# A change to a kernel

A Trainium2 kernel in raw Bass. Each change is traced through the code before it is run; then its result is given, and at the end why.

## The inputs

The reference program's inputs, by name, type and shape:

~~~text
L0_attn_a_x: float32 [4, 1024, 128]
L0_attn_a_cantor_coords: float32 [256]
L0_attn_a_Wq: float32 [128, 128]
L0_attn_a_Wk: float32 [128, 128]
L0_attn_a_Wv: float32 [128, 128]
L0_attn_a_Wo: float32 [128, 128]
L0_attn_a_bo: float32 [128]
L0_attn_b_Wq: float32 [128, 128]
L0_attn_b_bq: float32 [128]
L0_attn_b_Wk: float32 [128, 128]
L0_attn_b_bk: float32 [128]
L0_attn_b_Wv: float32 [128, 128]
L0_attn_b_bv: float32 [128]
L0_attn_b_Wo: float32 [128, 128]
L0_attn_b_bo: float32 [128]
L0_ffn_gate_w: float32 [128, 8]
L0_ffn_w1: float32 [8, 128, 512]
L0_ffn_w2: float32 [8, 512, 128]
~~~

## The kernel

This version passes the check below. Parts that the changes do not touch are left out, as marked.

~~~python
from contextlib import ExitStack
import numpy as np
import concourse.bass as bass
from concourse import mybir
F32 = mybir.dt.float32
BF16 = mybir.dt.bfloat16
U16 = mybir.dt.uint16
U32 = mybir.dt.uint32
I32 = mybir.dt.int32
ALU = mybir.AluOpType
ACT = mybir.ActivationFunctionType
AX_X = mybir.AxisListType.X
# ... lines 13 to 17 left out
TB = S // P
# ... lines 19 to 31 left out
E, F = 8, 512
FC = F // P
U = 2
UT = TT // U
TOP = 2
ST = UT * TOP + E - 1
# ... lines 38 to 46 left out
TO = 4
NO = TB // TO
DEEP = 2 * TO
# ... lines 50 to 57 left out
def bf16_bits(a):
    return (np.ascontiguousarray(a, dtype=np.float32).view(np.uint32) >> 16).astype(np.uint16)
def constants():
    r = np.arange(P) % ROWS
    near, far = r[:, None], np.arange(KEYS_A)[None, :]
    windows = [np.where((far >= near + QH * half) & (far < near + QH * half + WIN), 0.0, MASKED) for half in range(2)]
    query_rows = np.tile(np.eye(QH), (J, G))
    add_a, add_b = np.zeros((P, KEYS_A)), np.zeros((P, P))
    shifts = np.zeros((P, TB, 2, G * QB))
    for j in range(J):
        add_a[j * ROWS:j * ROWS + 2] = 1
        add_b[j * ROWS:j * ROWS + 2] = 1
        for i, pos in enumerate(GLOBALS):
            add_b[j * ROWS + 2 + i, QB + i] = MASKED
            shifts[j * ROWS + 2 + i, pos // P, pos // QB % 2] = 1
        add_b[j * ROWS + 2 + NG, KEYS_B:] = MASKED
        shifts[j * ROWS + 2 + NG] = 1
    masks = np.concatenate([*windows, query_rows, add_a, add_b], axis=1)
    cols = np.zeros((P, 1), np.float32)
    heads = np.zeros((P, H), np.float32)
    heads[np.arange(P), 4 * ((np.arange(P) // D) % G) + np.arange(P) // ROWS] = 1
    stack = np.zeros((P, G), np.float32)
    stack[np.arange(P), (np.arange(P) // D) % G] = 1
    sums = np.broadcast_to(np.repeat(np.eye(G), D, axis=1).reshape(1, G * ROWS), (P, G * ROWS))
    before = (np.arange(P)[:, None] < np.arange(P)[None, :]).astype(np.float32)
    slot_tiles = np.tile(np.arange(ST, dtype=np.float32), (P, 1))
    experts = np.tile(np.arange(E, dtype=np.float32), (P, 1))
    table = np.concatenate([np.eye(P, dtype=np.float32), cols, heads, stack, experts, sums, before,
                            slot_tiles], axis=1)
    return bf16_bits(masks), bf16_bits(shifts.reshape(P, -1)), np.ascontiguousarray(table.astype(np.float32))
PAIRS = ((0, 1), (2, 3), (6, 7))
RIDE = "ride"
class Signal:
    def __init__(self, ctx, nc, name, events, by=1):
        self.sem = ctx.enter_context(nc.semaphore(name))
        self.value = {event: (i + 1) * by for i, event in enumerate(events)}
    def __getitem__(self, event):
        return self.value[event]
class Engine:
    def __init__(self, engine):
        self.engine, self.reached = engine, {}
    def wait_ge(self, signal, value):
        if self.reached.get(signal, 0) < value:
            self.engine.wait_ge(signal.sem, value)
            self.reached[signal] = value
def order(step):
    def prepare(l, b):
        return [*(("moments", "a", l, b, h) for h in range(2)), *(("norm", "a", l, b, h) for h in range(2)),
                *(("turn", l, b, c) for c in range(TB // 4)), ("edges", l, b)]
    def route(l, u):
        stages = []
        for b in range(u * B // U, (u + 1) * B // U):
            stages += [*(("moments", "f", l, b, h) for h in range(2)), *(("norm", "f", l, b, h) for h in range(2))]
        for c in range(UT // 4):
            stages += [("fturn", l, u, c), ("gates", l, u, c)]
        return [*stages, ("weigh", l, u), ("count", l, u), ("weights", l, u), ("tiles", l, u), ("slots", l, u),
                ("owners", l, u)]
    def combine(l, u):
        return [("fetch", l, u, t) for t in range(3)] + [("add", l, u, t) for t in range(UT)]
    ring = [0]
    def pairs():
        first, second = PAIRS[ring[0] % 3], PAIRS[(ring[0] + 1) % 3]
        ring[0] += 2
        return (*first, *second)
    def attention(l):
        n_tiles = B * TB
        beside = {}
        def plan(p, slot, *stages):
            beside.setdefault((p, slot), []).extend(stages)
        for b in range(B):
            at = b * TB
            if b:
                moments, norms, turns, (edges,) = [prepare(l, b)[i:j] for i, j in ((0, 2), (2, 4), (4, 6), (6, 7))]
                for i in range(2):
                    plan(at - 13 + i, "M", moments[i])
                    plan(at - 11 + i, "M", norms[i])
                    plan(at - 8 + i, "M", turns[i])
                plan(at - 7, "M", edges)
            plan(max(at - 9, -1), "M", ("bias", l, b))
            for h in range(2):
# ... lines 138 to 149 stand in the diff
                    plan(at + p, "V", ("gturn", l, b, c))
                plan(at + 6, "V", ("gout", l, b))
                plan(at + 7, "R", ("gback", l, b))
                plan(at + 7, "M", *(("patch", l, b, k) for k in range(NO)))
        if l:
            combined = combine(0, 1)
# ... lines 156 to 172 stand in the diff
        plan(p + 2, "M", ("slots", l, 0), ("scatter", l, 0))
        plan(p + 3, "M", ("owners", l, 0))
        assert all(len(stages) == 1 for (p, slot), stages in beside.items() if slot == "R")
        def beside_it(p, slot):
            for stage in beside.pop((p, slot), []):
                step(*stage, RIDE if slot == "R" else (5, 5))
        for p in range(-6, n_tiles + (1, 5)[l]):
            if 0 <= p + 1 < n_tiles:
                step("exps", l, (p + 1) // TB, (p + 1) % TB, pairs())
            beside_it(p, "E")
            if 0 <= p < n_tiles:
                step("values", l, p // TB, p % TB, None)
                beside_it(p, "R")
                step("sums", l, p // TB, p % TB, None)
            beside_it(p, "V")
            if 0 <= p + LEAD < n_tiles:
                at = (p + LEAD) // TB, (p + LEAD) % TB
                step("score", l, *at, pairs())
                if at[1] % TG == TG - 1:
                    step("rows", l, at[0], at[1] // TG, None)
            beside_it(p, "M")
        assert not beside
    def experts(l, early, late):
        step("load", l, 0, 0, None)
        if l == 0:
            step("fold", 1, (6, 7))
        n_tiles, at = U * ST, lambda m: (l, m // ST, m % ST)
        beside = [(early, 0, ST // 2), (late, ST + 4, ST - 8)]
        done = [0, 0]
        for m in range(n_tiles + 3):
            for i, (stages, start, within) in enumerate(beside):
                while done[i] < len(stages) and done[i] < len(stages) * (m - 1 - start) / within:
                    step(*stages[done[i]], (6, 7))
                    done[i] += 1
            if m < n_tiles:
                step("own_w1", *at(m), None)
            if 0 <= m - 1 < n_tiles:
                if (m - 1) % LOT == 0 and m - 1 + LOT < n_tiles:
                    step("load", l, (m - 1 + LOT) // ST, (m - 1 + LOT) % ST // LOT, None)
                step("xturn", *at(m - 1), None)
            if 0 <= m - 2 < n_tiles:
                step("first", *at(m - 2), None)
            if 0 <= m - 3 < n_tiles:
                step("second", *at(m - 3), None)
        assert done == [len(early), len(late)]
    for stage in prepare(0, 0):
        step(*stage, (6, 7))
    attention(0)
    experts(0, [*route(0, 1), ("scatter", 0, 1)], combine(0, 0) + prepare(1, 0))
    attention(1)
    experts(1, [*route(1, 1), ("scatter", 1, 1)], combine(1, 0))
    for stage in combine(1, 1):
        step(*stage, (6, 7))
def banks_of(kind, key, bks):
    if kind == "turn":
        return [bks[key[-1] % 2]]
    if kind in ("keys", "queries", "values_in", "output", "gscore"):
        return [5]
    if kind in ("score", "exps"):
        return list(bks)
    if kind == "sums":
        return [4]
    if kind == "count":
        return list(bks)
    if kind in ("gquery", "fturn", "fold", "gturn", "gout"):
        return [bks[0]]
    if kind == "gates":
        return [bks[1]]
    if kind == "xturn":
        return [(key[1] * ST + key[2]) % 2]
    if kind == "first":
        return [2 + (key[1] * ST + key[2]) % 2]
    if kind == "second":
        return [4 + (key[1] * ST + key[2]) % 2]
    return []
ROUTING = ("topf", "wdif", "hot", "both", "upto", "wsum", "wtop0", "wtop1", "rank1", "rank2", "tiles1", "tiles2",
           "tiles3", "tiles4", "tiles5", "rank3", "own0", "slot0", "own1", "slot1", "placed", "owner1", "owner2",
           "owner3", "owned")
def build(nc, x_in, w_a, bo_a, w_b, bo_b, b_cols_in, gate_w, w1, w2, masks_in, shifts_in, table_in, out):
    with ExitStack() as ctx:
# ... lines 253 to 270 left out
        gate = sb("gate", [P, E])
        w1_sb = sb("w1_sb", [P, E, F])
        w2_sb = sb("w2_sb", [P, E, FC, C])
        masks = sb("masks", [P, 5 * P], BF16)
        table = sb("table", [P, P + 1 + H + G + E + G * ROWS + P + ST])
# ... lines 276 to 291 left out
        logits = sb("logits", [P, UT, E])
# ... lines 293 to 299 left out
        hot = sb("hot", [P, TOP, UT, E])
        both = sb("both", [P, UT, E])
        whole = sb("whole", [P, UT, E])
        upto = sb("upto", [P, UT, E])
        rank = sb("rank", [P, UT, E])
        ones = sb("ones", [P, P])
        n_int = sb("n_int", [P, 2, E], U32)
        n_flt = sb("n_flt", [P, 3, E])
        hit = sb("hit", [P, UT, E])
        slot_f = sb("slot_f", [P, TOP, UT])
        slot = sb("slot", [P, U, TOP, UT], U32)
        passed = sb("passed", [1, ST, E])
        owner_f = sb("owner_f", [1, 2, ST])
        owner = sb("owner", [1, U, ST], I32)
        shared, at = pt[:].rearrange("p r j n -> p (r j n)"), 0
# ... lines 315 to 330 left out
        at = P + 1
        table_ap = []
        for n in (H, G, E, G * ROWS, P, ST):
            table_ap.append(table[:, at:at + n])
            at += n
        head_of, stack_of, iota_e, stack_sums, before, iota_s = table_ap
# ... lines 337 to 352 left out
            return pt[:, half, j, :].rearrange("p (h g q) -> p h g q", g=G, q=QH)
        def nth_tile(u, n):
            return u * ST + n
        def tile_at(m):
            return m // ST, m % ST
        def part_of(l, b, blk):
            return (2 * (l * B + b) + blk // HB) % RING
        def keys_of(l, blk):
            at = blk % HB * (QB, KEYS_B)[l]
            return blk // HB, slice(at, at + (KEYS_A, KEYS_B)[l])
        stages, nth, fills, riding = [], {}, [0] * 8, set()
        def note(kind, *rest):
            key, bks = rest[:-1], rest[-1]
            stages.append((kind, *key))
            if bks == RIDE:
                nth[kind, key, 0] = nth[kind, key, 1] = 4, fills[4]
                riding.add((kind, key))
                return
            for j, bk in enumerate(banks_of(kind, key, bks)):
                nth[kind, key, j] = bk, fills[bk]
                fills[bk] += 1
        order(note)
        def fill(kind, *key, j=0):
            return nth[kind, key, j]
        def rides(kind, *key):
            return ((kind, key) in riding, 2 * P if (kind, key) in riding else 0)
        def read_by(kind, *key):
            if (kind, key) in riding:
                return ridden, ridden[(kind, *key)]
            bk, n = fill(kind, *key, j=int(kind == "count"))
            return free[bk], n + 1
        def events(kind):
            return [s[1:] for s in stages if s[0] == kind]
        def signal(name, its_events, by=1):
            return Signal(ctx, nc, name, its_events, by)
        full = [signal(f"full{i}", range(fills[i])) for i in range(8)]
        free = [signal(f"free{i}", range(fills[i])) for i in range(8)]
        got_x = [signal(f"got_x{b}", [0], 16) for b in range(B)]
        got_table, got_cols, got_gate = signal("got_table", [0], 16), signal("got_cols", [0], 16), signal("got_gate", [0], 16)
        got_w = [signal(f"got_w_attn{l}", [0], 16) for l in range(2)]
        got_bo = [signal(f"got_bo{l}", [0], 16) for l in range(2)]
        got_w1, got_w2 = signal("got_w1", [0], 16), signal("got_w2", [0], 16)
        got_masks, got_shifts = signal("got_masks", [0], 16), signal("got_shifts", [0], 16)
        made = signal("made", ["ones", "zeros", "power", "edge"])
        blank = signal("blank", [0])
        zeroed = [signal(f"zeroed{u}", zero_parts, 16) for u in range(U)]
        measured = signal("measured", [(*key, what) for key in events("moments")
                                       for what in ("bn", "agg", "veps")[:2 + key[-1]]])
        scaled = signal("scaled", [key[:-1] for key in events("moments") if key[-1]])
        centred = signal("centred", [key[:-1] for key in events("norm") if key[-1] == 0])
        normed = signal("normed", [(*key[:-1], t) for key in events("norm") for t in range(4 * key[-1], 4 * key[-1] + 4)])
        norms = [key[:-1] for key in events("norm") if key[-1]]
        edged = signal("edged", events("edges"))
        negated = signal("negated", [(*key, what) for key in events("rows") for what in ("turned", "high", "low")])
        row_in = [signal(f"row_in{r}", [key for key in events("rows") if key[-1] % 2 == r], 128) for r in range(2)]
        biased = signal("biased", events("bias"))
        inverted = signal("inverted", events("sums"))
        patched = signal("patched", events("patch"))
        folded = signal("folded", ["columns"])
        gquery = signal("gquery", events("gquery"))
        gmax = signal("gmax", [(*key, what) for key in events("gmax") for what in ("max", "shift", "part")])
        gexp = signal("gexp", events("gmax"))
        gout_done = signal("gout_done", [(*key, what) for key in events("gback") for what in ("own", "all")])
        topped = signal("topped", [(*key, what) for key in events("gates") for what in ("top", "topi")])
        ridden = signal("ridden", [s for s in stages if (s[0], s[1:]) in riding and s[0] != "gback"])
        routing = signal("routing", [(*key, what) for key in events("weigh") for what in ROUTING])
        wexp_done = signal("wexp_done", events("weigh"))
        scattered = [signal(f"scattered{u}", [(l, u) for l in range(2)], 16 * UT * TOP) for u in range(U)]
        loaded = [signal(f"loaded{r}", [key for key in events("load") if (key[1] * LOTS + key[2]) % 2 == r], 16)
                  for r in range(2)]
        w1_in = signal("w1_in", events("own_w1"))
        stored = [signal(f"stored{r}", [(*key[:2], key[2] // LOT) for key in events("second")
                                        if key[2] % LOT == LOT - 1 and nth_tile(*key[1:]) // LOT % 2 == r], 16)
                  for r in range(2)]
        fetched = [signal(f"fetched{r}", [(l, u, t) for l in range(2) for u in range(U) for t in range(UT) if t % 4 == r],
                          16 * TOP) for r in range(4)]
        added = signal("added", [(*key, i) for key in events("add") for i in range(TOP)])
        written = signal("written", [(u, t) for u in range(U) for t in range(3, UT, 4)], 16)
        def every(parts):
            def step(kind, *rest):
# ... lines 433 to 445 stand in the diff
            return full[bk], n + 1
        def pt_read(l, b, t):
            if t >= 2:
                return values_read(l, b, t - 2)
            if b > 0:
                return values_read(l, b - 1, TB - 2 + t)
            if l > 0:
                bk, n = fill("second", 0, U - 1, ST - 1)
                return full[bk], n + 1
            return None
        def attention_before(l, b):
            return (l, b - 1) if b else (l - 1, B - 1) if l else None
        def group_before(l, b, u, back=1):
            at = (l * B + b) * NU + u - back
            return (at // NU // B, at // NU % B, at % NU) if at >= 0 else None
        def half_read(l, b, h):
            bk, n = fill("exps", l, b, h * TB // 2 + TB // 2 - 1, j=J - 1)
            return full[bk], n + 1
        block = ctx.enter_context(nc.Block())
        def sync_program(engine):
            sp = Engine(engine)
            nc.sync.dma_start(x[:, 0:TB, :], x_dram[0]).then_inc(got_x[0].sem, 16)
            nc.sync.dma_start(table[:], table_in).then_inc(got_table.sem, 16)
            nc.sync.dma_start(b_cols[:], b_cols_in).then_inc(got_cols.sem, 16)
            nc.sync.dma_start(w_attn[0][:], w_a.rearrange("m c e -> c m e")).then_inc(got_w[0].sem, 16)
            nc.sync.dma_start(masks[:].bitcast(U16), masks_in).then_inc(got_masks.sem, 16)
            nc.sync.dma_start(shifts[:].bitcast(U16), shifts_in).then_inc(got_shifts.sem, 16)
            for b in range(1, B):
                nc.sync.dma_start(x[:, b * TB:(b + 1) * TB, :], x_dram[b]).then_inc(got_x[b].sem, 16)
            def rows(l, b, u, bks):
                sp.wait_ge(negated, negated[l, b, u, "low"])
                sp.wait_ge(got_shifts, 16)
                before = attention_before(l, b)
                if before:
                    e_bk, e_n = fill("exps", *before, u * TG + TG - 1, j=J - 1)
                    sp.wait_ge(full[e_bk], e_n + 1)
                columns = slice(u * TG * BANK, (u + 1) * TG * BANK)
                for part in range(2):
                    strips = shifts[part:P:ROWS, columns].rearrange("j (r n) -> j r n", n=P)
                    for i in range(P // ROWS):
                        nc.sync.dma_start(strips[:, :, i * ROWS:(i + 1) * ROWS],
                                          neg[i * ROWS:(i + 1) * ROWS, u % 2, part, :]).then_inc(row_in[u % 2].sem, 16)
            def load(l, u, lot, bks):
                xs_tiles = xs_dram[u].rearrange("(n p) c -> p n c", p=P)
                nth = u * LOTS + lot
                sp.wait_ge(scattered[u], scattered[u][l, u])
                if nth < 2:
                    sp.wait_ge(*values_read(l, B - 1, TB - 1))
                else:
                    bk, n = fill("xturn", l, *tile_at((nth - 2) * LOT + LOT - 1))
                    sp.wait_ge(full[bk], n + 1)
                nc.sync.dma_start(xs[:, nth % 2, :, :], xs_tiles[:, lot * LOT:(lot + 1) * LOT, :]).then_inc(
                    loaded[nth % 2].sem, 16)
            def second(l, u, n, bks):
                if n % LOT != LOT - 1:
                    return
                lot, r = n // LOT, (u * LOTS + n // LOT) % 2
                ys_tiles = ys_dram[u].rearrange("(n p) c -> p n c", p=P)
                bk, nf = fill("second", l, u, n)
                sp.wait_ge(free[bk], nf + 1)
                if l:
                    for t in range(UT - 4, UT):
                        sp.wait_ge(fetched[t % 4], fetched[t % 4][0, u, t])
                nc.sync.dma_start(ys_tiles[:, lot * LOT:(lot + 1) * LOT, :], ys[:, r, :, :]).then_inc(
                    stored[r].sem, 16)
            def add(l, u, t, bks):
                if l == 0 or t % 4 != 3:
                    return
                at = u * UT + t
                b, tb = at // TB, at % TB
                sp.wait_ge(added, added[l, u, t, TOP - 1])
                nc.sync.dma_start(out_dram[b][:, tb - 3:tb + 1, :], x[:, at - 3:at + 1, :]).then_inc(written.sem, 16)
            order(every({"rows": rows, "load": load, "second": second, "add": add}))
            sp.wait_ge(written, written[U - 1, UT - 1])
        def tensor_program(engine):
            pe = Engine(engine)
            mm, transpose = nc.tensor.matmul, nc.tensor.transpose
            def turn(l, b, c, bks):
                bk, n = fill("turn", l, b, c)
                pe.wait_ge(free[bk], n)
# ... lines 526 to 635 left out
            def output(l, b, k, bks):
                bk, n = fill("output", l, b, k)
                v_bk, v_n = fill("sums", l, b, k * TO + TO - 1)
# ... lines 639 to 642 left out
                for t in range(TO):
                    ins = mm(bank[bk][:, t * C:(t + 1) * C], on[:, k * TO + t, :], w_attn[l][:, 3, :], start=t == 0,
                             stop=t == TO - 1, skip_group_check=True)
# ... lines 646 to 652 left out
            def gquery_(l, b, bks):
                bk, n = fill("gquery", l, b)
                ride, at = rides("gquery", l, b)
# ... lines 656 to 660 left out
            def gscore(l, b, h, bks):
                bk, n = fill("gscore", l, b, h)
                pe.wait_ge(gquery, gquery[l, b])
# ... lines 664 to 691 left out
                bk, n = fill("gback", l, b)
                at = rides("gback", l, b)[1]
                o_bk, o_n = fill("gout", l, b)
                pe.wait_ge(free[o_bk], o_n + 1)
                pe.wait_ge(free[bk], n)
                transpose(bank[bk][:, at:at + P], gsel[:].rearrange("p h n -> p (h n)"), eye)
            def fturn(l, u, c, bks):
                bk, n = fill("fturn", l, u, c)
                pe.wait_ge(free[bk], n)
                for t in range(4 * c, 4 * c + 4):
                    pe.wait_ge(normed, normed["f", l, u * B // U + t // TB, t % TB])
                    ins = transpose(bank[bk][:, (t % 4) * P:(t % 4 + 1) * P], fxn[:, t, :], eye)
                ins.then_inc(full[bk].sem, 1)
            def gates(l, u, c, bks):
                bk, n = fill("gates", l, u, c)
                ride, at = rides("gates", l, u, c)
                t_bk, t_n = fill("fturn", l, u, c)
                pe.wait_ge(free[t_bk], t_n + 1)
                pe.wait_ge(got_gate, 16)
                pe.wait_ge(free[bk], n)
                for t in range(4):
                    ins = mm(bank[bk][:, at + t * E:at + (t + 1) * E], gT[:, t * P:(t + 1) * P], gate[:],
                             start=not ride and t == 0, stop=t == 3, skip_group_check=True)
                if not ride:
                    ins.then_inc(full[bk].sem, 1)
            def count(l, u, bks):
                flat = both[:].rearrange("p t n -> p (t n)")
                ride, at = rides("count", l, u)
                pe.wait_ge(made, made["ones"])
                pe.wait_ge(routing, routing[l, u, "both"])
                for j, counter in enumerate((ones[:], before)):
                    bk, n = fill("count", l, u, j=j)
                    first = at + (j * UT * E if ride else 0)
                    pe.wait_ge(free[bk], n)
                    ins = mm(bank[bk][:, first:first + UT * E], counter, flat, start=not ride, stop=True,
                             skip_group_check=True)
                    if not ride:
                        ins.then_inc(full[bk].sem, 1)
            def xturn(l, u, n, bks):
                lot, r = n // LOT, (u * LOTS + n // LOT) % 2
                bk, nf = fill("xturn", l, u, n)
                pe.wait_ge(loaded[r], loaded[r][l, u, lot])
                pe.wait_ge(free[bk], nf)
                transpose(bank[bk][:, 0:P], xs[:, r, n % LOT, :], eye).then_inc(full[bk].sem, 1)
            second_weights = {}
            def first(l, u, n, bks):
                pe.wait_ge(routing, routing[l, u, "owned"])
                second_weights[l, u, n] = nc.tensor.value_load(owner[0:1, u, n:n + 1], min_val=0, max_val=(E - 1) * F)
                m = nth_tile(u, n)
                bk, nf = fill("first", l, u, n)
                t_bk, t_n = fill("xturn", l, u, n)
                pe.wait_ge(free[t_bk], t_n + 1)
                pe.wait_ge(w1_in, w1_in[l, u, n])
                pe.wait_ge(free[bk], nf)
                for k in range(FC):
                    ins = mm(bank[bk][:, k * P:(k + 1) * P], w1_own[:, m % AHEAD, k * P:(k + 1) * P], xsT[:, m % 2, :],
                             start=k == 0, stop=k == FC - 1, skip_group_check=True)
                ins.then_inc(full[bk].sem, 1)
            def second(l, u, n, bks):
                weights = w2_flat[:, bass.DynSlice(second_weights.pop((l, u, n)), F)]
                bk, nf = fill("second", l, u, n)
                h_bk, h_n = fill("first", l, u, n)
                pe.wait_ge(free[h_bk], h_n + 1)
                pe.wait_ge(got_w2, 16)
                pe.wait_ge(free[bk], nf)
                for k in range(FC):
                    ins = mm(bank[bk][:, 0:C], hidT[:, nth_tile(u, n) % 2, k * P:(k + 1) * P], weights[:, k * C:(k + 1) * C],
                             start=k == 0, stop=k == FC - 1)
                ins.then_inc(full[bk].sem, 1)
            order(every({
                "turn": turn, "keys": keys, "queries": queries, "score": score, "values_in": values_in, "exps": exps,
                "values": values, "sums": sums, "output": output, "fold": fold,
                "gquery": gquery_, "gscore": gscore, "gturn": gturn, "gout": gout_, "gback": gback, "fturn": fturn, "gates": gates,
                "count": count, "xturn": xturn, "first": first, "second": second}))
        def vector_program(engine):
            dve = Engine(engine)
            copy, ts, tt = nc.vector.tensor_copy, nc.vector.tensor_scalar, nc.vector.tensor_tensor
            stt, scan = nc.vector.scalar_tensor_tensor, nc.vector.tensor_tensor_scan
            nc.vector.memset(ones[:], 1.0).then_inc(made.sem, 1)
            nc.vector.memset(turned[:], 0.0).then_inc(made.sem, 1)
# ... lines 772 to 778 stand in the diff
                ins.then_inc(measured.sem, 1)
                dve.wait_ge(measured, measured[site, l, b, h, "bn"])
                for t in tiles:
                    ins = nc.vector.bn_aggr(mv[:, t, :], stats[:, t, :])
                ins.then_inc(measured.sem, 1)
                if h:
                    dve.wait_ge(measured, measured[site, l, b, h, "agg"])
                    ts(veps[:], mv[:, :, 1], EPS, None, ALU.add).then_inc(measured.sem, 1)
            def norm(site, l, b, h, bks):
                if h:
                    return
                dve.wait_ge(scaled, scaled[site, l, b])
                before = norms.index((site, l, b)) - 1
                if before >= 0:
                    dve.wait_ge(normed, normed[(*norms[before], TB - 1)])
                stt(out=shift[:], in0=mv[:, :, 0], scalar=-1.0, in1=rstd[:], op0=ALU.mult, op1=ALU.mult).then_inc(
                    centred.sem, 1)
            def edges(l, b, bks):
                for c in range(TB // 4):
                    bk, n = fill("turn", l, b, c)
                    dve.wait_ge(free[bk], n + 1)
                if l == 0:
                    ends = ext[:, b % 2, :]
                    copy(ends[:, 0:PAD], ends[:, PAD:PAD + 1].broadcast_to([P, PAD]))
                    copy(ends[:, PAD + S:EXT_A], ends[:, PAD + S - 1:PAD + S].broadcast_to([P, PAD])).then_inc(edged.sem, 1)
                    return
                blocks = ext[:, b % 2, :].rearrange("p (n k) -> p n k", k=KEYS_B)
                for i, pos in enumerate(GLOBALS):
                    src = (pos // QB) * KEYS_B + pos % QB
                    ins = copy(blocks[:, :, QB + i], ext[:, b % 2, src:src + 1].broadcast_to([P, NBLK]))
                ins.then_inc(edged.sem, 1)
            def keys(l, b, h, i, bks):
                bk, n = fill("keys", l, b, h, i)
                width = (512, HKEYS - 512)[i]
                dve.wait_ge(full[bk], n + 1)
                dve.wait_ge(got_cols, 16)
                dve.wait_ge(got_table, 16)
                before = attention_before(l, b)
                if before:
                    dve.wait_ge(*half_read(*before, h))
                ts(kk[:, h, 512 * i:512 * i + width], bank[bk][:, 0:width], b_cols[:, 1:2] if l else no_bias, None,
                   ALU.add).then_inc(free[bk].sem, 1)
            def score(l, b, t, bks):
                n_keys, u = (KEYS_H, KEYS_B)[l], t // TG
                if group_before(l, b, u, 2):
                    dve.wait_ge(negated, negated[(*group_before(l, b, u, 2), "turned")])
                for j in range(J):
                    bk, n = fill("score", l, b, t, j=j)
                    dve.wait_ge(full[bk], n + 1)
                    nc.vector.reduce_max(mx[:, u % 2, j, t % TG].rearrange("p b g -> p (b g)"),
                                         bank[bk][:, 0:4 * n_keys].rearrange("p (h k) -> p h k", h=4),
                                         AX_X).then_inc(free[bk].sem, 1)
            def rows(l, b, u, bks):
                for t in range(u * TG, (u + 1) * TG):
                    for j in range(J):
                        bk, n = fill("score", l, b, t, j=j)
                        dve.wait_ge(free[bk], n + 1)
                before = group_before(l, b, u, 2)
                nc.vector.transpose(turned_mx[:, u % 2, :], mx[:, u % 2].rearrange("p j t b g -> p (j t b g)")).then_inc(
                    negated.sem, 1)
                if before:
                    dve.wait_ge(row_in[u % 2], row_in[u % 2][before])
                dve.wait_ge(negated, negated[l, b, u, "turned"])
                ts(neg[:, u % 2, 0, :], turned_mx[:, u % 2, :], -1.0, None, ALU.mult).then_inc(negated.sem, 1)
                dve.wait_ge(negated, negated[l, b, u, "high"])
                stt(out=neg[:, u % 2, 1, :], in0=turned_mx[:, u % 2, :], scalar=-1.0, in1=neg[:, u % 2, 0, :], op0=ALU.mult,
                    op1=ALU.subtract).then_inc(negated.sem, 1)
            def sums(l, b, t, bks):
                bk, n = fill("sums", l, b, t)
                dve.wait_ge(full[bk], n + 1)
                if (l, b, t) == (1, 0, 0):
                    f_bk, f_n = fill("fold", l)
                    dve.wait_ge(full[f_bk], f_n + 1)
                nc.vector.reciprocal(rden[:], bank[bk][:, P:2 * P]).then_inc(inverted.sem, 1)
                before = attention_before(l, b)
                if before:
                    o_bk, o_n = fill("output", *before, t // TO)
                    dve.wait_ge(full[o_bk], o_n + 1)
                dve.wait_ge(inverted, inverted[l, b, t])
                tt(on[:, t, :], bank[bk][:, 0:P], rden[:], ALU.mult).then_inc(free[bk].sem, 1)
            def patch(l, b, k, bks):
                dve.wait_ge(gout_done, gout_done[l, b, "all"])
                v_bk, v_n = fill("sums", l, b, k * TO + TO - 1)
                dve.wait_ge(free[v_bk], v_n + 1)
                for i, pos in enumerate(GLOBALS):
                    if pos // (TO * P) == k:
                        ins = copy(on[:, pos // P, pos % P:pos % P + 1], gout[:, b % 2, i:i + 1])
                ins.then_inc(patched.sem, 1)
            def output(l, b, k, bks):
                bk, n = fill("output", l, b, k)
                dve.wait_ge(full[bk], n + 1)
                dve.wait_ge(biased, biased[l, b])
                tiles = x[:, b * TB + k * TO:b * TB + (k + 1) * TO, :]
# ... lines 872 to 882 left out
            def gquery_(l, b, bks):
                bk, n = fill("gquery", l, b)
                at = rides("gquery", l, b)[1]
                dve.wait_ge(full[bk], n + 1)
                dve.wait_ge(got_cols, 16)
                read, value = read_by("gquery", l, b)
# ... lines 889 to 893 left out
                tt(gbd[:], gq[:].rearrange("p (o n) -> p o n", o=1).broadcast_to([P, H, NG]), own_head,
                   ALU.mult).then_inc(gquery.sem, 1)
# ... lines 896 to 911 left out
            def gates(l, u, c, bks):
# ... lines 913 to 916 left out
                copy(logits[:, 4 * c:4 * c + 4, :], bank[bk][:, at:at + 4 * E].rearrange("p (t n) -> p t n", t=4)).then_inc(
# ... lines 918 to 926 left out
            def weigh(l, u, bks):
# ... lines 928 to 930 left out
                iota3 = iota_e.rearrange("p (o n) -> p o n", o=1).broadcast_to([P, UT, E])
                dve.wait_ge(routing, routing[l, u, "topf"])
                for i in range(TOP):
                    ins = tt(hot[:, i], iota3, topf[:, :, i:i + 1].broadcast_to([P, UT, E]), ALU.is_equal)
# ... lines 935 to 944 left out
            def count(l, u, bks):
                ride, at = rides("count", l, u)
                for j, counts in enumerate((whole, rank)):
                    bk, n = fill("count", l, u, j=j)
                    first = at + (j * UT * E if ride else 0)
                    dve.wait_ge(full[bk], n + 1)
                    ins = copy(counts[:].rearrange("p t n -> p (t n)"), bank[bk][:, first:first + UT * E])
# ... lines 952 to 956 left out
                for n in range(E):
                    ins = scan(upto[:, :, n], ones[:, 0:UT], whole[:, :, n], 0.0, ALU.mult, ALU.add)
                ins.then_inc(routing.sem, 1)
            def tiles(l, u, bks):
# ... lines 961 to 971 left out
                scan(n_flt[:, 1], ones[:, 0:E], n_flt[:, 0], 0.0, ALU.mult, ALU.add).then_inc(routing.sem, 1)
# ... lines 973 to 975 left out
                stt(out=rank[:], in0=n_flt[:, 2:3, :].broadcast_to([P, UT, E]), scalar=float(P), in1=rank[:],
                    op0=ALU.mult, op1=ALU.add).then_inc(routing.sem, 1)
            def slots(l, u, bks):
                dve.wait_ge(routing, routing[l, u, "rank3"])
                for i in range(TOP):
                    if i:
                        dve.wait_ge(routing, routing[l, u, f"slot{i - 1}"])
# ... lines 983 to 985 left out
                dve.wait_ge(routing, routing[l, u, f"slot{TOP - 1}"])
# ... lines 987 to 989 left out
                copy(slot[:, u], slot_f[:]).then_inc(routing.sem, 1)
            def owners(l, u, bks):
                tt(passed[:], iota_s[0:1, :].rearrange("p (s o) -> p s o", o=1).broadcast_to([1, ST, E]),
                   n_flt[0:1, 1:2, :].broadcast_to([1, ST, E]), ALU.is_ge).then_inc(routing.sem, 1)
# ... lines 994 to 996 left out
                ts(owner_f[:, 1, :], owner_f[:, 0, :], E - 1.0, float(F), ALU.min, ALU.mult).then_inc(routing.sem, 1)
# ... lines 998 to 1002 left out
            def own_w1(l, u, n, bks):
# ... lines 1004 to 1011 left out
                offset = nc.vector.value_load(owner[0:1, u, n:n + 1], min_val=0, max_val=(E - 1) * F)
# ... lines 1013 to 1029 left out
            order(every({
                "moments": moments, "norm": norm, "edges": edges, "keys": keys, "score": score, "rows": rows,
                "sums": sums, "patch": patch, "output": output, "fold": fold, "gquery": gquery_, "gmax": gmax_,
# ... lines 1033 to 1035 left out
        def scalar_program(engine):
# ... lines 1037 to 1050 left out
            def norm(site, l, b, h, bks):
                act.wait_ge(centred, centred[site, l, b])
                first = 0
                if site == "a":
# ... lines 1055 to 1068 left out
            def turn(l, b, c, bks):
# ... lines 1070 to 1072 left out
                if before:
                    for last in (fill("queries", *before, 1), fill("values_in", *before, 1, HB // 4 - 1),
                                 *([fill("gquery", *before)] if before[0] else [])):
# ... lines 1076 to 1167 left out
        def gpsimd_program(engine):
            pool = Engine(engine)
            nc.gpsimd.memset(vz[:].rearrange("p r n j c -> p (r n j c)"), 0.0).then_inc(blank.sem, 1)
            def moments(site, l, b, h, bks):
# ... lines 1172 to 1174 left out
                pool.wait_ge(measured, measured[site, l, b, h, "veps"])
                before = norms.index((site, l, b)) - 1
# ... lines 1177 to 1187 left out
            def scatter(l, u, bks):
# ... lines 1189 to 1195 left out
                for t in range(UT):
                    for i in range(TOP):
                        nc.gpsimd.indirect_dma_start(
                            xs_dram[u], bass.IndirectOffsetOnAxis(slot[:, u, i, t:t + 1], 0), fxn[:, t, :],
                            None).then_inc(scattered[u].sem, 16)
            def fetch(l, u, t, bks):
# ... lines 1202 to 1209 left out
                for i in range(TOP):
                    nc.gpsimd.indirect_dma_start(
                        got[:, t % 4, i, :], None, ys_dram[u],
                        bass.IndirectOffsetOnAxis(slot[:, u, i, t:t + 1], 0)).then_inc(fetched[t % 4].sem, 16)
# ... lines 1214 to 1222 left out
def kernel(**inputs):
# ... lines 1224 to 1231 left out
    for i, n in enumerate(("bq", "bk", "bv")):
# ... lines 1233 to 1258 left out
~~~

## The check

Each version is built for the chip and then run in the instruction-level simulator with its race detector on. The run must end, and the outputs must be finite and agree with the reference within bounds. A version can fail by a data race, a semaphore race, a deadlock, NaN or inf, wrong values, a read of memory that it has not written, or a refusal by the build. The simulator fills memory that was never written with NaN and refuses most reads of bytes that still belong to an earlier tile.

## Change 1, to the kernel above

~~~diff
--- before.py
+++ after.py
@@ -138,12 +138,12 @@
                 for i in range(2):
                     plan(at + 4 * h - 6 + i, "E", ("keys", l, b, h, i))
                 plan(at + 4 * h - 5, "V", ("queries", l, b, h))
-            for p, slot, h, c in ((-6, "M", 0, 0), (-4, "M", 0, 1), (-2, "M", 1, 0), (1, "E", 1, 1)):
+            for p, slot, h, c in ((-6, "M", 0, 0), (-4, "M", 0, 1), (-2, "M", 1, 0), (-1, "M", 1, 1)):
                 plan(at + p, slot, ("values_in", l, b, h, c))
             for k in range(NO):
-                plan(at + TO * k + (4, 8)[l], "E", ("output", l, b, k))
+                plan(at + (4 + 4 * k, 8 + k)[l], "E", ("output", l, b, k))
             if l:
-                plan(at - 4, "R" if b else "V", ("gquery", l, b))
+                plan(at - (5 if b else 4), "R" if b else "V", ("gquery", l, b))
                 plan(at - 3, "E", ("gscore", l, b, 0))
                 plan(at, "V", ("gscore", l, b, 1), ("gmax", l, b))
                 for c, p in enumerate((1, 2, 4, 5)):
@@ -156,17 +156,17 @@
             plan(-6, "M", *combined[0:3])
             for t in range(UT):
                 plan(-3 + t // 2, "M", combined[3 + t])
-        when = (((8, 9, 10, 11), (16, 17, 18, 19)), ((15, 16, 17, 18), (20, 21, 22, 23)))[l]
+        when = (((7, 8, 9, 10), (15, 16, 17, 17)), ((8, 9, 10, 10), (16, 17, 18, 18)))[l]
         for b in range(B // U):
             for h in range(2):
                 plan(when[b][h], "M", ("moments", "f", l, b, h))
                 plan(when[b][2 + h], "M", ("norm", "f", l, b, h))
-        for c, (p, slot) in enumerate((((12, "V"), (13, "V"), (20, "V"), (21, "V")),
-                                       ((24, "M"), (25, "M"), (26, "M"), (27, "M")))[l]):
+        for c, (p, slot) in enumerate((((12, "V"), (13, "V"), (18, "V"), (20, "V")),
+                                       ((13, "M"), (15, "M"), (19, "M"), (20, "E")))[l]):
             plan(p, slot, ("fturn", l, 0, c))
-        for c, p in enumerate(((13, 14, 21, 22), (25, 26, 27, 28))[l]):
+        for c, p in enumerate(((13, 14, 19, 21), (14, 16, 20, 21))[l]):
             plan(p, "R", ("gates", l, 0, c))
-        p = (22, 28)[l]
+        p = 21
         plan(p, "M", ("weigh", l, 0))
         plan(p + 1, "R", ("count", l, 0))
         plan(p + 1, "M", ("weights", l, 0), ("tiles", l, 0))
@@ -433,13 +433,13 @@
                 if kind in parts:
                     parts[kind](*rest)
             return step
-        def x_ready(l, b, routed):
+        def x_ready(l, b, h, routed):
             if routed:
-                bk, n = fill("output", l, b, NO - 1)
+                bk, n = fill("output", l, b, h)
                 return free[bk], n + 1
             if l == 0:
                 return got_x[b], 16
-            u, t = b * TB // UT, (b * TB + TB - 1) % UT
+            u, t = b * TB // UT, (b * TB + 4 * h + 3) % UT
             return added, added[0, u, t, TOP - 1]
         def values_read(l, b, t):
             bk, n = fill("sums", l, b, t)
@@ -772,7 +772,7 @@
             nc.vector.memset(power[:], -0.5).then_inc(made.sem, 1)
             nc.vector.memset(kk[:, :, HKEYS:KCOLS], 0.0).then_inc(made.sem, 1)
             def moments(site, l, b, h, bks):
-                dve.wait_ge(*x_ready(l, b, site == "f"))
+                dve.wait_ge(*x_ready(l, b, h, site == "f"))
                 tiles = range(4 * h, 4 * h + 4)
                 for t in tiles:
                     ins = nc.vector.bn_stats(stats[:, t, :], x[:, b * TB + t, :])
~~~

### Trace

1. The hunks in order.
 - `attention`: `values_in` (h 1, c 1) moves from (at+1, "E") to (at-1, "M"). Layer 1 outputs move from at+8, at+12 to at+8, at+9. Riding `gquery` moves from at-4 to at-5. Bank 5 and ridden bank 4 are touched.
 - `when`, `fturn`, `gates` and `p`: the routing of unit 0 moves earlier. `stats`, `mv`, `rstd`, `shift`, `fxn`, `gT`, `logits` and banks 4 and 5 are touched.
 - `x_ready` takes `h`: it selects a `free` value for the matching `output`, or an `added` value for the half.
 - `moments` on the Vector engine passes `h`.
 No tile, shape or semaphore is added.

2. Sizes. `moments` uses `range(4 * h, 4 * h + 4)` for two halves, so TB = 8, and TO = 4 gives NO = 2. Four fturn entries give UT = 16. With U = 2 there are 32 tiles, so B = 4. Attention positions are `at` = 0, 8, 16, 24. Within one p the order is exps, E, values, R, sums, V, score, M.

3. Does each half of x exist when its moments run? In layer 0, b = 0, outputs sit at 4 E and 8 E, and moments at 7 M and 8 M. For b = 1, outputs are at 12 and 16, moments at 15 and 16. In layer 1, outputs are at 8, 9 and 16, 17, with moments at 8, 9 and 16, 17, all M after E. `output` k handles `b * TB + k * TO` for four tiles, exactly the tiles of half h = k. The new wait, `fill("output", l, b, h)` with `free[bk], n + 1`, therefore names the right fill. The final x write of `output` is left out, but the same function serves k = 0 and k = 1.

4. For layer 1 site "a", t = (b*8 + 4h + 3) % 16: b = 1 gives 11 and 15; b = 2 gives 3 and 7; b = 3 gives 11 and 15. Unit u is 0 for b = 0, 1 and 1 for b = 2, 3. `added` has every key (0, u, t, 1). Adds of unit 1 are at -3 + t//2, so t = 3 is at -2 and t = 7 at 0; b = 2 moments are at 3 and 4. For b = 3, t = 15 is at 4, ahead of 12. The waits point backwards and cover the four tiles read.

5. Do the shared statistics interleave? Site "a" uses at-13, at-12 for moments and at-11, at-10 for norms: b = 1 at -5..-2, b = 2 at 3..6, b = 3 at 11..14. Layer 0 "f" is 7..10 and 15..17; layer 1 "f" is 8..10 and 16..18. The intervals are disjoint. Equal entries 17, 17, 10, 10 and 18, 18 are appended with h = 0 first, so the `norm` order is kept. In addition `centred` waits for `normed[(*norms[before], TB - 1)]`. The norm reads both halves of x after `scaled`, which follows both halves' moments on the Vector queue. No overwrite appears here.

6. R slots, because of `assert all(len(stages) == 1 ...)`. Layer 0: gates 13, 14, 19, 21, count 22. Layer 1: gates 14, 16, 20, 21, count 22, gback 7, 15, 23, 31, gquery 3, 11, 19. All are distinct and inside 0..31. The old gquery position 20 would have collided with gates c = 2, which accounts for the move.

7. Riding columns: gates use 32 columns from 2P = 256; count uses 128 columns each from 256 and 384, ending at 512. At most one ride enters each bank 4 fill. Gates use `start=not ride`, so the ride clears no written-bits. `ridden` follows `stages`, whose order the Vector program walks too. This closes.

8. Does gquery still follow its inputs? Turns are at at-8 and at-7 M and edges at at-7 M; gquery is at at-5 R. The preceding b's last gscore is at at-8 V, before the new gquery writes `gbd`; the following gscore at at-3 waits `gquery[l, b]`. The exact input wait is left out, but every candidate stage among these precedes it.

9. `values_in` at at-1 M: c 0 of the same half is already at at-2 M. The previous batch's gout is at at-2 V, and tile at-1's values are issued before M of at-1. For any RING of at least 2, the previous readers of that half lie earlier in the order. For b = 0 the position -1 lies inside the loop from -6. The evacuation's waits are left out; the order gives no backward wait.

10. Layer 1 outputs. Patches for both k are at at+7 M, after gback at at+7 R, and sums t = 7 is at at+7. Outputs at at+8 E and at+9 E follow them. The next batch's sums wait `full[o_bk], o_n + 1` for `t // TO`: t = 0 is at at+8 after E, and t = 4 is at at+12 after at+9. The last output is at 33, within 37. `on` is safe and no cycle forms.

11. fturn against normed. Layer 0: c 2 at 18 V after norm 17 M, c 3 at 20. Layer 1: c 0 at 13 after 10, c 2 at 19 M and c 3 at 20 E, both after 18 M. Each fturn precedes its gates.

12. Is `gT` reused too soon? Gates c reads `gT[:, t * P:(t + 1) * P]` for t 0..3 with no c index, so there is one copy. Layer 0 keeps gates c-1 ahead of fturn c: 13 R before 13 V, 14 before 18, 19 before 20. Layer 1, c 3 at 20 **E** precedes gates c 2 at 20 **R**, a new inversion. The tensor program now transposes c 3 into bank 5 before the c 2 matmuls. The transpose itself writes only PSUM, so damage requires its evacuation to write `gT` before gates c 2 has read it.

13. The fturn evacuation is left out. Previously full of fturn c already implied that gates c-1 had finished, because the Trainium skill states that matmuls complete in program order on the tensor engine. That implication is lost for c 3. If the evacuation waits explicitly on gates c-1, through its fill or `read_by`, the write is still ordered: the ride's fill is that of sums 20. Whether that wait exists cannot be read from the printed lines.

14. Could such a wait deadlock? The tensor queue does exps 21, fturn c 3, values 20, gates c 2, sums 20. Gates c 2 waits for fturn c 2's `free`, from 19 M, and bank 4's earlier `free`. Values 20 uses tile 20's exponentials, produced at p = 19. None of these visible needs is after the c 3 evacuation, so sums 20 can complete and release it. Gates c 3 then waits for `free[t_bk], t_n + 1`, as printed.

15. Weigh at 21 M follows gates c 3 at 21 R. Count 22 R, weights and tiles 22 M, slots and scatter 23 M, owners 24 M keep their sequence. In layer 1, the adds that use earlier routing results end at p = 4. These close by schedule and by the `routing` waits.

16. Weighing. The new half-waits, R slots, statistics and output reuse close. The riskiest new access is the layer 1 overwrite of `gT` by fturn c 3, issued ahead of gates c 2; it is a race only if the left-out evacuation lacks a wait for gates c-1. The nearest printed closing line is `pe.wait_ge(free[t_bk], t_n + 1)`, which protects each gates read from starting early but not from the later overwrite. No printed line establishes a failure, so the forecast is a pass with a data race as the main remaining risk.

Verdict before the run: it passes the check (chance of passing: 62 in 100).

### Result

The version passed the check. It also gave the right result on a Trainium2 chip.

## Why change 1 passed

A near version deadlocked:

~~~text
DeadlockException: Deadlock detected!
simulate(): machine quiescent with 19 timeline(s) still parked — deadlock:
  core 0 I-14867: parked on SemWait { wait: SyncWait { sync_type: semaphore, id: 113, ant_name: Some("free5"), wait_mode: sem_ge_imm, wait_value: Some(40), wait_reg: None }, receive_overhead_ns: 7 }
  core 0 I-159: parked on SemWait { wait: SyncWait { sync_type: semaphore, id: 140, ant_name: Some("negated"), wait_mode: sem_ge_imm, wait_value: Some(33), wait_reg: None }, receive_overhead_ns: 0 }
[cut]
~~~

From that version to this one:

~~~diff
--- before.py
+++ after.py
@@ -157,5 +157,5 @@
             for t in range(UT):
                 plan(-3 + t // 2, "M", combined[3 + t])
-        when = (((8, 9, 10, 11), (15, 16, 17, 17)), ((9, 10, 11, 12), (16, 17, 18, 18)))[l]
+        when = (((7, 8, 9, 10), (15, 16, 17, 17)), ((8, 9, 10, 10), (16, 17, 18, 18)))[l]
         for b in range(B // U):
             for h in range(2):
@@ -434,11 +434,11 @@
                     parts[kind](*rest)
             return step
-        def x_ready(l, b, routed):
+        def x_ready(l, b, h, routed):
             if routed:
-                bk, n = fill("output", l, b, NO - 1)
+                bk, n = fill("output", l, b, h)
                 return free[bk], n + 1
             if l == 0:
                 return got_x[b], 16
-            u, t = b * TB // UT, (b * TB + TB - 1) % UT
+            u, t = b * TB // UT, (b * TB + 4 * h + 3) % UT
             return added, added[0, u, t, TOP - 1]
         def values_read(l, b, t):
@@ -773,5 +773,5 @@
             nc.vector.memset(kk[:, :, HKEYS:KCOLS], 0.0).then_inc(made.sem, 1)
             def moments(site, l, b, h, bks):
-                dve.wait_ge(*x_ready(l, b, site == "f"))
+                dve.wait_ge(*x_ready(l, b, h, site == "f"))
                 tiles = range(4 * h, 4 * h + 4)
                 for t in tiles:
~~~

The easiest place to break was the wait that starts the routed `moments`. The Vector engine's queue is strict FIFO (skill page), so a `moments` that waits for a `free` value which a later Vector stage must raise can never proceed.

In layer 0, b = 1, `output` k = 0 and k = 1 stand at 12 E and 16 E, and `moments` h = 0 at 15 M. `bk, n = fill("output", l, b, h)` makes h = 0 wait only for the output at 12, whose four tiles are exactly those it reads. Half 1, at 16 M, follows the output at 16 E.

The near version used `fill("output", l, b, NO - 1)`, so `moments` at 15 waited for the output at 16. Bank 5 fills before that output: 12 each for b = 0 and b = 2, 13 for b = 1 (its other output is the one awaited), and two `fturn`, giving 39. Hence n + 1 = 40, the message's `free5` value. The `negated` wait for 33 is likely downstream: 11 row groups of three increments, and the Vector engine raises them. Layer 1, b = 1 has the same inversion, `moments` at 16 against the output at 17, but is met later.

The trace in hindsight. The forecast was right. Step 3 decided it: it paired `output` k with half h and placed outputs at 12 and 16 against moments at 15 and 16. It did not state that the whole-batch wait would deadlock at 15. Steps 3, 8, 9, 13 and 16 leaned on left-out lines. Step 16 ranked the `gT` overwrite as riskiest; the inversion in step 12 is real (`fturn` c 3 at 20 E, `gates` c 2 at 20 R). The race detector reported nothing there, which settles that doubt for the simulator; the chip gave the right result, though the ordering line is not printed.

To carry over. When a stage is moved earlier in a schedule shared by in-order queues, check, where its own engine releases the exact fill it waits for, that the releasing stage is still ahead of it in its own queue. If not, narrow the wait to the part actually read, as the half-wise `x_ready` does here.
